# A change to a kernel

A Trainium2 kernel in Tile for eight cores. Each change is traced through the code before it is run; then its result is given, and at the end why.

## The kernel

This version passes the check below.

~~~python
import concourse.bass as bass
import concourse.tile as tile
from concourse import mybir
from concourse.masks import make_identity
from concourse.replica_groups import get_cc_xor_peer_info
BF = mybir.dt.bfloat16
F32 = mybir.dt.float32
AF = mybir.ActivationFunctionType
OP = mybir.AluOpType
AX = mybir.AxisListType
ET = mybir.EngineType
NE = 8
NH = 341
OFF = (0, 128, 213)
CUT = (0, 256, 384, 512)
OUT = ((0,), (1, 2))
def input_shard_spec():
    return {"x": (("core_a", "core_b"), None, None, None)}
def _popcount(info):
    return bin(info.peer_dma_mask).count("1")
def kernel(tc, ins, outs):
    nc = tc.nc
    out = outs[0][:, :, :, :]
    ins = {k: a[tuple(slice(None) for _ in a.shape)] for k, a in ins.items()}
    with (
        tc.sbuf_pool(name="const", bufs=1) as cp,
        tc.sbuf_pool(name="work", bufs=4) as wp,
        tc.manual_schedule(),
    ):
        _body(tc, nc, ins, out, cp, wp)
def _body(tc, nc, ins, out, cp, wp):
    def sb(name, shape, dt=BF):
        return cp.tile(shape, dt, name=name)
    def route(arm, to_rank):
        return get_cc_xor_peer_info(arm.logical, (arm.logical % 8) ^ to_rank, node_id_4=arm.node_id_4)
    def flat(a):
        return a.rearrange("p a b -> p (a b)")
    ps1 = tc.psum_pool(name="ps1", bufs=1)
    pp = ps1.__enter__()
    S = [pp.tile([128, 2, 512], F32, name=f"S{k}") for k in range(3)]
    K = [pp.tile([128, 512], F32, name=f"K{k}") for k in range(2)]
    KB = [k[:].bitcast(BF) for k in K]
    SB = [flat(k[:]).bitcast(BF) for k in S]
    xs = sb("xs", [128, 2, 512])
    ident = sb("ident", [128, 128])
    perm = sb("perm", [128, 128])
    wqk = sb("wqk", [16, 2, 128])
    bqc = sb("bqc", [16, 1])
    wv = sb("wv", [128, 128])
    gam = sb("gam", [128, 1])
    bvr = sb("bvr", [1, 128])
    pbr = sb("pbr", [1, 128])
    pbb = sb("pbb", [128, 128])
    tpb = [sb(f"tpb{i}", [128, 128], F32) for i in range(2)]
    tph = sb("tph", [128, 2, 128])
    qkvw = sb("qkvw", [128, 2, 512])
    brow = sb("brow", [8, 128])
    lb = sb("lb", [128, 32])
    pw = sb("pw", [128, 8, 128])
    rw = sb("rw", [8, 128])
    w1t = sb("w1t", [128, 2656])
    w3t = sb("w3t", [128, 2656])
    wtl = sb("wtl", [128, 2, 128])
    wtt = sb("wtt", [128, 2, 128])
    w2t = sb("w2t", [128, 3, 1024])
    ones = sb("ones", [1, 128])
    junk = sb("junk", [128, 512])
    eps5 = sb("eps5", [128, 1], F32)
    permf = sb("permf", [128, 128], F32)
    xin = ins["x"][0].rearrange("c h w -> c (h w)")
    nc.sync.dma_start(out=wqk[:, 1, :], in_=ins["L0_conv_Wk"])
    for arm in tc.SwitchCoreId([ET.SP], n=128):
        s = arm.logical % 2
        nc.sync.dma_start(out=xs[:, 0, :], in_=xin[:, 512 * s:512 * (s + 1)])
        nc.sync.dma_start(out=xs[:, 1, :], in_=xin[:, 512 * (1 - s):512 * (2 - s)])
    nc.scalar.dma_start(out=wqk[:, 0, :], in_=ins["L0_conv_Wq"])
    nc.scalar.dma_start(out=wv[:], in_=ins["L0_conv_Wv"])
    nc.scalar.preload_act_table_set("natural_log_exp_and_others")
    nc.scalar.dma_start(out=rw[:], in_=ins["L1_ffn_router_w"])
    nc.scalar.dma_start(out=lb[:], in_=ins["L1_attn_lunchbox"])
    nc.vector.memset(junk[:], 0.0)
    nc.vector.memset(ones[:], 1.0)
    nc.vector.memset(eps5[:], 1e-5)
    lno = [sb(f"lno{k}", [128, 258]) for k in range(2)]
    for k in range(2):
        nc.vector.memset(lno[k][:, 256:258], 0.0)
    make_identity(nc, ident[:])
    nc.gpsimd.dma_start(out=bqc[:], in_=ins["L0_conv_bq"].unsqueeze(1))
    nc.gpsimd.dma_start(out=gam[:], in_=ins["L0_conv_gamma"].unsqueeze(0).to_broadcast([128, 1]))
    nc.gpsimd.dma_start(out=bvr[:], in_=ins["L0_conv_bv"].unsqueeze(0))
    nc.gpsimd.dma_start(out=pbr[:], in_=ins["L1_attn_proj_b"].unsqueeze(0))
    for arm in tc.SwitchCoreId([ET.Pool], n=128):
        s = arm.logical % 2
        for qv in range(2):
            lo = 1024 * qv + 512 * s
            nc.gpsimd.dma_start(out=qkvw[:, qv, :], in_=ins["L1_attn_qkv_w"][:, lo:lo + 512])
            nc.gpsimd.dma_start(
                out=brow[4 * qv:4 * qv + 4, :],
                in_=ins["L1_attn_qkv_b"][lo:lo + 512].rearrange("(h d) -> h d", h=4),
            )
        for hf in range(2):
            nc.gpsimd.tensor_copy(
                out=perm[:, 64 * hf:64 * hf + 64], in_=ident[:, 64 * (hf ^ s):64 * (hf ^ s) + 64]
            )
    nc.gpsimd.tensor_copy(out=permf[:], in_=perm[:])
    nc.gpsimd.dma_start(out=pbb[:], in_=ins["L1_attn_proj_b"].unsqueeze(0).to_broadcast([128, 128]))
    w1f = ins["L1_ffn_w1"].rearrange("e h c -> (e h) c")
    w3f = ins["L1_ffn_w3"].rearrange("e h c -> (e h) c")
    w2f = ins["L1_ffn_w2"].rearrange("e c h -> (e c) h")
    for j in range(3):
        nc.sync.dma_start_transpose(out=w2t[:, j, :], in_=w2f[:, OFF[j]:OFF[j] + 128])
    nc.sync.dma_start_transpose(out=w1t[:], in_=w1f[0:2656, :])
    nc.sync.dma_start_transpose(out=w3t[:], in_=w3f[0:2656, :])
    nc.sync.dma_start(out=pw[:], in_=ins["L1_attn_proj_w"].rearrange("(j d) c -> d j c", j=8))
    nc.sync.dma_start(out=wtl[:, 0, :], in_=w1f[2600:2728, :])
    nc.sync.dma_start(out=wtl[:, 1, :], in_=w3f[2600:2728, :])
    lnp = [sb(f"lnp{k}", [128, 258]) for k in range(2)]
    NP = len(CUT) - 1
    ya = [sb(f"ya{g}", [128, 8, CUT[o[-1] + 1] - CUT[o[0]]]) for g, o in enumerate(OUT)]
    yo = [sb(f"yo{g}", [128, CUT[o[-1] + 1] - CUT[o[0]]]) for g, o in enumerate(OUT)]
    ccx = tc.collective(
        replica_groups=[list(range(8))], shared_outs=[lnp[0][:], lnp[1][:]] + [y[:] for y in ya], sems=2 + NP
    )
    cc = ccx.__enter__()
    def warm(n, ps, cols=128):
        for _ in range(n):
            nc.tensor.matmul(ps[:, 0:cols], junk[:, 0:128], junk[:, 0:cols], start=True, stop=True)
    a_sb = sb("a_sb", [128, 128])
    b_sb = sb("b_sb", [128, 1], F32)
    u = sb("u", [128, 512])
    wvt = sb("wvt", [128, 128])
    vt = sb("vt", [128, 8, 128])
    gamf = sb("gamf", [128, 1], F32)
    xres = sb("xres", [128, 512])
    warm(4, S[1][:, 1, :], 512)
    warm(2, S[1][:, 1, :])
    nc.tensor.matmul(S[2][:, 0, 0:128], wqk[:, 0, :], wqk[:, 1, :], start=True, stop=True)
    nc.vector.tensor_scalar(out=a_sb[:], in0=S[2][:, 0, 0:128], scalar1=0.25, scalar2=None, op0=OP.mult)
    warm(4, S[1][:, 1, :])
    nc.tensor.matmul(K[0][:, 0:1], wqk[:, 1, :], bqc[:], start=True, stop=True)
    nc.vector.tensor_scalar(out=b_sb[:], in0=K[0][:, 0:1], scalar1=0.25, scalar2=None, op0=OP.mult)
    nc.tensor.matmul(S[1][:, 0, 0:128], a_sb[:], xs[:, 0, 0:128], start=True, stop=True)
    nc.tensor.matmul(S[2][:, 0, 0:384], a_sb[:], xs[:, 0, 128:512], start=True, stop=True)
    nc.tensor.transpose(KB[1][:, 0:128], wv[:], ident[:])
    warm(2, S[0][:, 1, :])
    nc.vector.tensor_scalar(out=u[:, 0:128], in0=S[1][:, 0, 0:128], scalar1=b_sb[:], scalar2=None, op0=OP.add)
    nc.scalar.activation(out=u[:, 128:512], in_=S[2][:, 0, 0:384], func=AF.Identity, bias=b_sb[:])
    nc.vector.tensor_copy(out=wvt[:], in_=KB[1][:, 0:128])
    nc.vector.tensor_copy(out=gamf[:], in_=gam[:])
    rs = sb("rs", [128, 4], F32)
    nmax = sb("nmax", [128, 4], F32)
    rr = sb("rr", [128, 4], F32)
    t = sb("t", [128, 4, 128], F32)
    lnt = sb("lnt", [128, 4, 128])
    mv = sb("mv", [128, 4, 2], F32)
    st = sb("st", [128, 4, 6], F32)
    lv = sb("lv", [128, 4], F32)
    rstd = sb("rstd", [128, 4], F32)
    mv2 = sb("mv2", [128, 4, 2], F32)
    st2 = sb("st2", [128, 4, 6], F32)
    lv2 = sb("lv2", [128, 4], F32)
    rstd2 = sb("rstd2", [128, 4], F32)
    p = [sb(f"p{i}", [128, 1024]) for i in range(4)]
    pt = [sb(f"pt{i}", [128, 8, 128]) for i in range(4)]
    lsum = sb("lsum", [128, 1], F32)
    lsc = sb("lsc", [128, 1], F32)
    nmr = sb("nmr", [128, 4], F32)
    def scores(i):
        for b in range(2):
            nc.tensor.matmul(S[i % 3][:, b, :], u[:, 128 * i:128 * i + 128], xs[:, b, :], start=True, stop=True)
    def rowmax(i):
        nc.vector.tensor_reduce(
            out=nmax[:, i:i + 1], in_=flat(S[i % 3][:]), axis=AX.X, op=OP.max, negate=True
        )
    def expo(i):
        nc.scalar.activation(
            out=p[i][:], in_=flat(S[i % 3][:]), func=AF.Exp, bias=nmax[:, i:i + 1], accum_out=rs[:, i:i + 1]
        )
    def values(half):
        nc.tensor.matmul(
            K[1 - half][:], ones[:], bvr[:].unsqueeze(1).to_broadcast([1, 4, 128]), start=True, stop=False,
            skip_group_check=True,
        )
        for m in range(4):
            nc.tensor.matmul(
                K[1 - half][:, 128 * m:128 * m + 128], xs[:, half, 128 * m:128 * m + 128], wvt[:], start=False,
                stop=m == 3, skip_group_check=True,
            )
    def values_out(half):
        nc.scalar.activation(
            out=flat(vt[:, 4 * half:4 * half + 4, :]), in_=K[1 - half][:], func=AF.Copy, scale=gamf[:]
        )
    def ptrans(i, m0, m1, ps):
        for m in range(m0, m1):
            nc.tensor.transpose(ps[:, 128 * (m - m0):128 * (m - m0) + 128], p[i][:, 128 * m:128 * m + 128], ident[:])
    def pcopy(i, m0, m1, ps, eng):
        eng(out=flat(pt[i][:, m0:m1, :]), in_=ps[:, 0:128 * (m1 - m0)])
    def o_slot(i):
        return K[i % 2][:, 0:128]
    def attend(i):
        for m in range(8):
            nc.tensor.matmul(o_slot(i), pt[i][:, m, :], vt[:, m, :], start=m == 0, stop=m == 7)
    def recip(i):
        nc.vector.reciprocal(out=rr[:, i:i + 1], in_=rs[:, i:i + 1])
    def t_out(i):
        nc.vector.scalar_tensor_tensor(
            out=t[:, i, :], in0=o_slot(i), scalar=rr[:, i:i + 1], in1=xres[:, 128 * i:128 * i + 128],
            op0=OP.mult, op1=OP.add,
        )
    def bn(src, i, st, mv):
        nc.vector.bn_stats(out=st[:, i, :], in_=src[:, i, :])
    def ag(i, st, mv):
        nc.vector.bn_aggr(out=mv[:, i, :], in_=st[:, i, :])
    def root(i, mv, lv, rstd, n=1):
        j = i + n
        nc.scalar.activation(out=lv[:, i:j], in_=mv[:, i:j, 1], func=AF.Ln, bias=eps5[:])
        nc.scalar.activation(out=rstd[:, i:j], in_=lv[:, i:j], func=AF.Exp, scale=-0.5)
    def norm(dst, src, i, mv, rstd):
        nc.vector.tensor_scalar(
            out=dst[:, i, :], in0=src[:, i, :], scalar1=mv[:, i, 0:1], scalar2=rstd[:, i:i + 1],
            op0=OP.subtract, op1=OP.mult,
        )
    def norm_act(dst, src, i, mv, rstd):
        nc.scalar.activation(
            out=dst[:, i, :], in_=src[:, i, :], func=AF.Identity, scale=rstd[:, i:i + 1], bias=nmr[:, i:i + 1]
        )
    def shift(i, mv, rstd, n=1):
        nc.vector.scalar_tensor_tensor(
            out=nmr[:, i:i + n], in0=mv[:, i:i + n, 0], scalar=-1.0, in1=rstd[:, i:i + n], op0=OP.mult, op1=OP.mult
        )
    def lntrans(k):
        for q in range(2):
            nc.tensor.transpose(BB[2 * k][:, 128 * q:128 * q + 128], lnt[:, 2 * k + q, :], ident[:])
    def lnout(k):
        with nc.allow_low_precision(reason="the sum is an operand of a bf16 matmul"):
            nc.scalar.activation(
                out=lno[k][:, 0:256], in_=BB[2 * k][:, 0:256], func=AF.Copy, accum_out=lno[k][:, 256:257]
            )
    scores(0)
    values(0)
    scores(1)
    values(1)
    scores(2)
    rowmax(0)
    values_out(0)
    expo(0)
    rowmax(1)
    values_out(1)
    expo(1)
    scores(3)
    rowmax(2)
    ptrans(0, 0, 8, KB[1])
    for i in range(4):
        nc.tensor.transpose(KB[0][:, 128 * i:128 * i + 128], xs[:, 0, 128 * i:128 * i + 128], ident[:])
    expo(2)
    rowmax(3)
    expo(3)
    nc.vector.tensor_copy(out=xres[:], in_=KB[0][:, 0:512])
    ptrans(1, 0, 8, SB[1])
    pcopy(0, 0, 8, KB[1], nc.vector.tensor_copy)
    pcopy(1, 0, 8, SB[1], nc.vector.tensor_copy)
    ptrans(2, 0, 4, SB[2])
    ptrans(2, 4, 8, SB[2][:, 1024:2048])
    attend(0)
    pcopy(2, 0, 4, SB[2], nc.vector.tensor_copy)
    pcopy(2, 4, 8, SB[2][:, 1024:2048], nc.scalar.copy)
    nc.vector.reciprocal(out=rr[:], in_=rs[:])
    t_out(0)
    attend(1)
    ptrans(3, 0, 4, SB[0])
    ptrans(3, 4, 8, SB[1])
    pcopy(3, 0, 4, SB[0], nc.scalar.copy)
    nc.vector.tensor_reduce(out=lsum[:], in_=lb[:], axis=AX.X, op=OP.add)
    bn(t, 0, st, mv)
    t_out(1)
    pcopy(3, 4, 8, SB[1], nc.vector.tensor_copy)
    attend(2)
    attend(3)
    bn(t, 1, st, mv)
    ag(0, st, mv)
    t_out(2)
    ag(1, st, mv)
    root(0, mv, lv, rstd, 2)
    bn(t, 2, st, mv)
    t_out(3)
    ag(2, st, mv)
    root(2, mv, lv, rstd)
    bn(t, 3, st, mv)
    nc.vector.tensor_scalar(out=lsc[:], in0=lsum[:], scalar1=128.0 ** -0.5, scalar2=None, op0=OP.mult)
    ag(3, st, mv)
    norm(lnt, t, 0, mv, rstd)
    norm(lnt, t, 1, mv, rstd)
    root(3, mv, lv, rstd)
    norm(lnt, t, 2, mv, rstd)
    norm(lnt, t, 3, mv, rstd)
    ps1.__exit__(None, None, None)
    ps2 = tc.psum_pool(name="ps2", bufs=1, reuse_waits="tile")
    pq = ps2.__enter__()
    B = [pq.tile([128, 512], F32, name=f"B{k}") for k in range(8)]
    BB = [k[:].bitcast(BF) for k in B]
    nc.tensor.matmul(B[5][:, 0:8], brow[:], ident[0:8, 0:8], start=True, stop=True)
    nc.tensor.matmul(B[5][:, 8:16], rw[:], ident[0:8, 0:8], start=True, stop=True)
    def m_slot(h):
        return B[(6, 7, 4, 5)[h]][:, 0:128]
    def mix_start(h):
        if h < 2:
            nc.tensor.matmul(m_slot(h), ones[:], pbr[:], start=True, stop=False)
            nc.tensor.matmul(m_slot(h), permf[:], t[:, h, :], start=False, stop=False)
        elif h == 2:
            nc.tensor.matmul(m_slot(h), permf[:], tpb[0][:], start=True, stop=False)
        else:
            for p in range(2):
                nc.tensor.matmul(m_slot(h), perm[:], tph[:, p, :], start=p == 0, stop=False)
    for i in range(2):
        nc.gpsimd.tensor_tensor(out=tpb[i][:], in0=t[:, 2 + i, :], in1=pbb[:], op=OP.add)
    nc.gpsimd.tensor_copy(out=tph[:, 0, :], in_=tpb[1][:])
    nc.gpsimd.tensor_tensor(out=tph[:, 1, :], in0=tpb[1][:], in1=tph[:, 0, :], op=OP.subtract)
    mix_start(0)
    mix_start(1)
    mix_start(2)
    def proj_sum(j0, j1):
        for j in range(j0, j1):
            nc.tensor.matmul(B[5][:, 128:256], ident[:], pw[:, j, :], start=j == 0, stop=j == 7)
    proj_sum(0, 5)
    lntrans(0)
    proj_sum(5, 8)
    lnout(0)
    if True:
        def send():
            for arm in tc.SwitchCoreId([ET.Pool], n=128):
                r = route(arm, (arm.logical % 8) ^ 1)
                for k in range(2):
                    cc.remote_dma(
                        lnp[k][:], lno[k][:], remote_sem=cc.sems[k], pid=r.peer_pid,
                        routing_id=r.peer_routing_id, dma_engine_mask=r.peer_dma_mask,
                    )
        def receive(k):
            for arm in tc.SwitchCoreId([ET.Pool], n=128):
                r = route(arm, (arm.logical % 8) ^ 1)
                cc.wait_inc(cc.sems[k], _popcount(r), acquire=[lnp[k][:]])
        v = sb("v", [128, 4, 2, 2, 256])
        rwt = sb("rwt", [128, 8])
        bvh = sb("bvh", [128, 4], F32)
        bql = sb("bql", [128, 4], F32)
        g = sb("g", [128, 4], F32)
        qs = sb("qs", [128, 1])
        bvg = sb("bvg", [128, 4])
        pws = sb("pws", [128, 128])
        def vbank(sl, k, b):
            return B[((1, 3), (0, 2), (1, 3), (0, 2))[2 * sl + k][b]]
        def vproj(sl, k, heads=range(4)):
            src = (lno, lnp)[sl][k]
            for h in heads:
                nc.tensor.matmul(
                    vbank(sl, k, h // 2)[:, 256 * (h % 2):256 * (h % 2) + 256], qkvw[:, 1, 128 * h:128 * h + 128],
                    src[:, 0:256], start=True, stop=True,
                )
        def vout(sl, k, b, eng):
            eng(
                out=v[:, 2 * b:2 * b + 2, sl, k, :],
                in_=vbank(sl, k, b)[:, 0:512].rearrange("p (h n) -> p h n", h=2),
            )
        def qproj(src, i):
            for h in range(4):
                nc.tensor.matmul(
                    B[5][:, 16 + h:17 + h], qkvw[:, 0, 128 * h:128 * h + 128], src,
                    start=i + h == 0, stop=i == 2, skip_group_check=True,
                )
        for w in range(2):
            nc.tensor.transpose(BB[5][:, 512 + 128 * w:640 + 128 * w], wtl[:, w, :], ident[:])
        nc.vector.tensor_copy(out=flat(wtt[:]), in_=BB[5][:, 512:768])
        lntrans(1)
        lnout(1)
        send()
        vproj(0, 0)
        vout(0, 0, 0, nc.scalar.copy)
        nc.vector.tensor_copy(out=bvh[:], in_=B[5][:, 4:8])
        nc.vector.tensor_copy(out=rwt[:], in_=B[5][:, 8:16])
        nc.vector.tensor_scalar(
            out=bql[:], in0=B[5][:, 0:4], scalar1=lsc[:], scalar2=1024.0, op0=OP.mult, op1=OP.mult
        )
        nc.vector.tensor_copy(out=pws[:], in_=B[5][:, 128:256])
        with nc.allow_low_precision(reason="the sum is an operand of a bf16 matmul"):
            nc.vector.tensor_tensor(out=qs[:], in0=lno[0][:, 256:257], in1=lno[1][:, 256:257], op=OP.add)
        vout(0, 0, 1, nc.vector.tensor_copy)
        vproj(0, 1)
        qproj(qs[:], 0)
        vout(0, 1, 0, nc.scalar.copy)
        vout(0, 1, 1, nc.vector.tensor_copy)
        receive(0)
        qproj(lnp[0][:, 256:257], 1)
        vproj(1, 0, (0, 1))
        vout(1, 0, 0, nc.scalar.copy)
        receive(1)
        qproj(lnp[1][:, 256:257], 2)
        vproj(1, 1, (0, 1))
        vproj(1, 0, (2, 3))
        vproj(1, 1, (2, 3))
        nc.vector.scalar_tensor_tensor(
            out=g[:], in0=B[5][:, 16:20], scalar=lsc[:], in1=bql[:], op0=OP.mult, op1=OP.add
        )
        pg = [sb(f"pg{h}", [128, 8, 128]) for h in range(4)]
        def scale_proj(h, j0=0, j1=8):
            nc.vector.tensor_scalar(
                out=pg[h][:, j0:j1, :], in0=pw[:, j0:j1, :], scalar1=g[:, h:h + 1], scalar2=None, op0=OP.mult
            )
        nc.gpsimd.tensor_tensor(
            out=flat(pg[3][:]), in0=flat(pw[:]), in1=g[:, 3:4].to_broadcast([128, 1024]), op=OP.mult
        )
        nc.gpsimd.memset(w2t[0:43, 2, :], 0.0)
        scale_proj(0, 0, 4)
        scale_proj(0, 4, 8)
        nc.vector.tensor_tensor(out=bvg[:], in0=bvh[:], in1=g[:], op=OP.mult)
        for h in range(2):
            nc.scalar.copy(out=v[:, h, 1, 1, :], in_=vbank(1, 1, 0)[:, 256 * h:256 * h + 256])
        vout(1, 0, 1, nc.scalar.copy)
        scale_proj(1)
        scale_proj(2)
        vout(1, 1, 1, nc.scalar.copy)
        t2b = sb("t2b", [128, 4, 128])
        xn = sb("xn", [128, 4, 128])
        xt = sb("xt", [128, 2, 2, 256])
        def mix(h):
            vh = v[:, h].rearrange("d a b (p j) -> d (a b p) j", j=8)
            for j in range(8):
                nc.tensor.matmul(m_slot(h), vh[:, :, j], pg[h][:, j, :], start=False, stop=False)
            nc.tensor.matmul(
                m_slot(h), bvg[:, h:h + 1].to_broadcast([128, 128]), pws[:], start=False, stop=True
            )
        def stats(h):
            nc.vector.bn_stats(out=st2[:, h, :], in_=m_slot(h))
        def norm2(h):
            nc.vector.tensor_scalar(
                out=xn[:, h, :], in0=m_slot(h), scalar1=mv2[:, h, 0:1], scalar2=rstd2[:, h:h + 1],
                op0=OP.subtract, op1=OP.mult,
            )
        def plain(h):
            nc.scalar.copy(out=t2b[:, h, :], in_=m_slot(h))
        xp = (BB[0], BB[2])
        def xtrans(h):
            for kind, m in ((0, ident), (1, perm)):
                lo = 256 * kind + 128 * (h % 2)
                nc.tensor.transpose(xp[h // 2][:, lo:lo + 128], xn[:, h, :], m[:])
        mix_start(3)
        for h in range(4):
            mix(h)
        stats(0)
        ag(0, st2, mv2)
        root(0, mv2, lv2, rstd2)
        plain(0)
        stats(1)
        ag(1, st2, mv2)
        root(1, mv2, lv2, rstd2)
        plain(1)
        stats(2)
        norm2(0)
        ag(2, st2, mv2)
        root(2, mv2, lv2, rstd2)
        stats(3)
        ag(3, st2, mv2)
        root(3, mv2, lv2, rstd2)
        norm2(1)
        xtrans(0)
        warm(2, B[1], 512)
        norm2(2)
        xtrans(1)
        warm(1, B[1], 512)
        norm2(3)
        nc.scalar.preload_act_table_set("silu_and_others")
        plain(2)
        for kind in range(2):
            nc.vector.tensor_copy(out=xt[:, 0, kind, :], in_=xp[0][:, 256 * kind:256 * kind + 256])
        xtrans(2)
        xtrans(3)
        for kind in range(2):
            nc.vector.tensor_copy(out=xt[:, 1, kind, :], in_=xp[1][:, 256 * kind:256 * kind + 256])
        nc.vector.tensor_copy(out=t2b[:, 3, :], in_=m_slot(3))
        lg = B[3][:, 0:32].rearrange("p (i e) -> p i e", i=4)
        sg = sb("sg", [128, 24, 512])
        hh = sb("hh", [128, 24, 512])
        xe = [sb(f"xe{e}", [128, 512]) for e in range(NE)]
        def wchunk(wt, tail, c):
            e, j = divmod(c, 3)
            if e == NE - 1 and j == 2:
                return wtt[:, tail, :]
            return wt[:, e * NH + OFF[j]:e * NH + OFF[j] + 128]
        def up1_bank(c):
            return B[(0, 1, 2, 7, 3, 4, 0, 1, 2, 7, 3, 4)[c] if c < 12 else (2, 4)[c % 2]]
        def up1_half(c, k):
            nc.tensor.matmul(
                B[k][:, 256 * c:256 * c + 256], wchunk(w1t, 0, c), xt[:, k, 1, :], start=True, stop=True
            )
        def up1(c, mm=True, act=True):
            b = up1_bank(c)
            if mm:
                nc.tensor.matmul(b[:, :], wchunk(w1t, 0, c), xt[:, :, 1, :], start=True, stop=True)
            if act:
                nc.scalar.activation(out=sg[:, c, :], in_=b[:, :], func=AF.Silu)
        HP = (4, 9, 14, 18)
        def up3(c):
            b = B[(5, 0, 1)[c % 3]]
            nc.tensor.matmul(b[:, :], wchunk(w3t, 1, c), xe[c // 3][:], start=True, stop=True)
            if c in HP:
                h3 = wp.tile([128, 512], BF, name="h3")
                nc.scalar.copy(out=h3[:, :], in_=b[:, :])
                nc.gpsimd.tensor_tensor(out=hh[:, c, :], in0=sg[:, c, :], in1=h3[:, :], op=OP.mult)
            else:
                nc.vector.tensor_tensor(out=hh[:, c, :], in0=sg[:, c, :], in1=b[:, :], op=OP.mult)
        def y_ps(a):
            return B[(7, 3, 6)[a]][:, 0:CUT[a + 1] - CUT[a]]
        def residual(a):
            n = CUT[a + 1] - CUT[a]
            for q in range(n // 128):
                nc.tensor.matmul(
                    y_ps(a)[:, 128 * q:128 * q + 128], t2b[:, CUT[a] // 128 + q, :], perm[:], start=q == 0,
                    stop=False, skip_group_check=True,
                )
        def down(c, a):
            e, j = divmod(c, 3)
            nc.tensor.matmul(
                y_ps(a), w2t[:, j, 128 * e:128 * e + 128], hh[:, c, CUT[a]:CUT[a + 1]],
                start=False, stop=c == 23, skip_group_check=True,
            )
        for k in range(2):
            for i in (2 * k, 2 * k + 1):
                nc.tensor.matmul(
                    lg[:, i, :], xt[:, k, 0, 128 * (i % 2):128 * (i % 2) + 128], rwt[:], start=True, stop=True
                )
            for c in range(2):
                up1_half(c, k)
        def silu_half(c, k):
            nc.scalar.activation(
                out=sg[:, c, 256 * k:256 * k + 256], in_=B[k][:, 256 * c:256 * c + 256], func=AF.Silu
            )
        nc.scalar.activation(
            out=sg[:, 0:2, 0:256], in_=B[0][:].rearrange("h (c n) -> h c n", c=2), func=AF.Silu
        )
        silu_half(0, 1)
        m8 = sb("m8", [128, 4, 8], F32)
        for i in range(4):
            nc.vector.max(out=m8[:, i, :], in_=lg[:, i, :])
        ld = sb("ld", [128, 4, 8], F32)
        nc.vector.tensor_tensor(out=ld[:], in0=lg, in1=m8[:, :, 0:1].to_broadcast([128, 4, 8]), op=OP.subtract)
        sel = sb("sel", [128, 4, 8], F32)
        nc.vector.tensor_tensor(out=sel[:], in0=lg, in1=m8[:, :, 1:2].to_broadcast([128, 4, 8]), op=OP.is_ge)
        th = sb("th", [128, 4, 8], F32)
        nc.scalar.activation(out=th[:], in_=ld[:], func=AF.Tanh, scale=0.5)
        silu_half(1, 1)
        up1(2)
        up1(3)
        for c in range(4, 9):
            up1(c, act=False)
        rc = sb("rc", [128, 4, 8], F32)
        se9 = sb("se9", [128, 4, 8], F32)
        nc.vector.tensor_scalar(out=se9[:], in0=sel[:], scalar1=1e-9, scalar2=None, op0=OP.add)
        nc.vector.tensor_scalar(out=rc[:], in0=th[:], scalar1=-1.0, scalar2=1.0, op0=OP.mult, op1=OP.add)
        nc.vector.reciprocal(out=rc[:], in_=rc[:])
        ws = sb("ws", [128, 4, 8], F32)
        qz = sb("qz", [128, 4, 8], F32)
        nc.vector.scalar_tensor_tensor(
            out=qz[:], in0=rc[:], scalar=0.5, in1=se9[:], op0=OP.subtract, op1=OP.mult
        )
        nc.vector.scalar_tensor_tensor(
            out=ws[:], in0=rc[:], scalar=0.5, in1=sel[:], op0=OP.subtract, op1=OP.mult
        )
        zd = sb("zd", [128, 4], F32)
        nc.vector.tensor_reduce(out=zd[:], in_=qz[:], axis=AX.X, op=OP.add)
        nc.vector.reciprocal(out=zd[:], in_=zd[:])
        gtb = sb("gtb", [128, 4, 8])
        nc.vector.tensor_tensor(
            out=gtb[:], in0=ws[:], in1=zd[:].unsqueeze(2).to_broadcast([128, 4, 8]), op=OP.mult
        )
        def gates(e):
            for i in range(4):
                nc.tensor.matmul(
                    B[(6, 4)[e]][:, 128 * i:128 * i + 128], gtb[:, i, e:e + 1].to_broadcast([128, 128]), perm[:],
                    start=True, stop=True,
                )
        def gated(e, k0=0, k1=2):
            nc.vector.tensor_tensor(
                out=xe[e][:, 256 * k0:256 * k1].rearrange("c (a n) -> c a n", n=256), in0=xt[:, k0:k1, 1, :],
                in1=B[(6, 4)[e]][:, 256 * k0:256 * k1].rearrange("c (a n) -> c a n", n=256), op=OP.mult,
            )
        for i in range(4):
            nc.tensor.matmul(B[5][0:8, 128 * i:128 * i + 128], gtb[:, i, :], perm[:], start=True, stop=True)
        gT = sb("gT", [8, 512])
        gates(0)
        gated(0, 0, 1)
        gated(0, 1, 2)
        for c in range(4, 10):
            if c == 6:
                nc.scalar.copy(out=gT[:], in_=B[5][0:8, :])
            up1(c, mm=c == 9)
        up1(10, act=False)
        gates(1)
        gated(1)
        gb = [sb(f"gb{e}", [128, 512]) for e in range(NE)]
        for e in range(2, NE):
            nc.sync.dma_start(
                out=gb[e][:], in_=gT[e:e + 1, :].unsqueeze(1).to_broadcast([1, 128, 512])
            )
        def spread(e):
            nc.gpsimd.tensor_tensor(
                out=xe[e][:].rearrange("c (a n) -> c a n", a=2), in0=xt[:, :, 1, :],
                in1=gb[e][:].rearrange("c (a n) -> c a n", a=2), op=OP.mult,
            )
        spread(2)
        spread(3)
        LAG = 8
        EARLY = {3: ((0, 0),), 4: ((0, 1), (1, 0)), 5: ((1, 1), (2, 0)), 6: ((2, 1), (3, 0)), 7: ((3, 1),)}
        nb = 4
        n1 = 12
        residual(2)
        for c in range(24 + LAG):
            if c < 24:
                up3(c)
                if c == 2:
                    up1(11)
                if c in HP:
                    for e in ((4, 5), (6, 7), (), ())[HP.index(c)]:
                        spread(e)
                if c == 0:
                    up1(10, mm=False)
                while n1 < 24 and n1 - 9 < (4 if c in (2, 3) else min(c, 6 + (c - 6) * 10 / 15)):
                    up1(n1)
                    n1 += 1
            for k, a in EARLY.get(c, ()):
                for b in OUT[a]:
                    if k == 0 and b < 2:
                        residual(b)
                    down(k, b)
            if c >= 4 + LAG:
                k = c - LAG
                for _ in range(5 if k == 23 else 0):
                    down(nb, 1)
                    nb += 1
                down({18: 19, 19: 20, 20: 18}.get(k, k), 0)
            if c > 27:
                down(nb, 1)
                nb += 1
        for c in range(nb, 24):
            down(c, 1)
        for c in range(4, 24):
            down(c, 2)
        of = out.rearrange("b c h w -> c b (h w)").rearrange("c b (s n) -> c b s n", s=2)
        for g, pieces in enumerate(OUT):
            for a in pieces:
                lo = CUT[a] - CUT[pieces[0]]
                (nc.vector.tensor_copy if a == 2 else nc.scalar.copy)(
                    out=yo[g][:, lo:lo + CUT[a + 1] - CUT[a]], in_=y_ps(a)
                )
        for arm in tc.SwitchCoreId([ET.Pool, ET.SP], n=128):
            rank = arm.logical % 8
            for g, pieces in enumerate(OUT):
                lo, hi = CUT[pieces[0]], CUT[pieces[-1] + 1]
                if rank:
                    r = route(arm, 0)
                    for a in pieces:
                        cols = slice(CUT[a] - lo, CUT[a + 1] - lo)
                        cc.remote_dma(
                            ya[g][:, rank, cols], yo[g][:, cols], remote_sem=cc.sems[2 + a], pid=r.peer_pid,
                            routing_id=r.peer_routing_id, dma_engine_mask=r.peer_dma_mask,
                        )
                else:
                    total = sum(
                        _popcount(get_cc_xor_peer_info(arm.logical ^ q, q, node_id_4=arm.node_id_4))
                        for q in range(1, 8)
                    )
                    nc.sync.dma_start(out=of[:, 0, 0, lo:hi], in_=yo[g][:])
                    for a in pieces:
                        cc.wait_inc(cc.sems[2 + a], total, acquire=[ya[g][:]])
                    by = ya[g][:].rearrange("c (b s) n -> c b s n", s=2)
                    nc.sync.dma_start(out=of[:, :, 1, lo:hi], in_=by[:, :, 1, :])
                    nc.sync.dma_start(out=of[:, 1:4, 0, lo:hi], in_=by[:, 1:4, 0, :])
        ccx.__exit__(None, None, None)
        ps2.__exit__(None, None, None)
~~~

## The check

Each version is built for the chip and then run in the instruction-level simulator with its race detector on. The run must end, and the outputs must be finite and agree with the reference within bounds. A version can fail by a data race, a semaphore race, a deadlock, NaN or inf, wrong values, a read of memory that it has not written, or a refusal by the build. The simulator fills memory that was never written with NaN and refuses most reads of bytes that still belong to an earlier tile. Tile gives a tile its slot at its first write; tiles of one tag take their slots in the order in which the code first writes them, while other ready work may be reordered; a deadlock over slots is found when the kernel is built. The race detector takes semaphore waits and drains, with what follows from them, as order. Queue order serves between TensorE's matmuls and transposes, except in the row-tile case below; on another engine it does not order a compute instruction's write after an earlier compute instruction's read, whatever the distance. It also counts as data races, when nothing orders them, two engines on one PSUM bank and 32-partition quadrant, reads included; two matmuls from different row tiles of one tiling mode into one bank and quadrant; and two Pool instructions in which different Q7 cores both read or both write the same 16 partitions, the cores being counted from each operand's start partition. A wait on an engine's compute instruction covers its earlier compute instructions. Most reads of SBUF or PSUM bytes last written under another tensor's name are refused, padding included.

## Change 1, to the kernel above

~~~diff
--- before.py
+++ after.py
@@ -44,6 +44,7 @@
     xs = sb("xs", [128, 2, 512])
     ident = sb("ident", [128, 128])
     perm = sb("perm", [128, 128])
+    perm2 = sb("perm2", [128, 128])
     wqk = sb("wqk", [16, 2, 128])
     bqc = sb("bqc", [16, 1])
     wv = sb("wv", [128, 128])
@@ -54,7 +55,8 @@
     tpb = [sb(f"tpb{i}", [128, 128], F32) for i in range(2)]
     tph = sb("tph", [128, 2, 128])
     qkvw = sb("qkvw", [128, 2, 512])
-    brow = sb("brow", [8, 128])
+    brow = sb("brow", [16, 128])
+    sel8 = sb("sel8", [16, 8])
     lb = sb("lb", [128, 32])
     pw = sb("pw", [128, 8, 128])
     rw = sb("rw", [8, 128])
@@ -71,8 +73,11 @@
     nc.sync.dma_start(out=wqk[:, 1, :], in_=ins["L0_conv_Wk"])
     for arm in tc.SwitchCoreId([ET.SP], n=128):
         s = arm.logical % 2
-        nc.sync.dma_start(out=xs[:, 0, :], in_=xin[:, 512 * s:512 * (s + 1)])
-        nc.sync.dma_start(out=xs[:, 1, :], in_=xin[:, 512 * (1 - s):512 * (2 - s)])
+        for o in range(2):
+            nc.sync.dma_start(
+                out=xs[:, o, :].rearrange("c (a n) -> c a n", a=2),
+                in_=xin.rearrange("c (a s n) -> c a s n", a=2, s=2)[:, :, s ^ o, :],
+            )
     nc.scalar.dma_start(out=wqk[:, 0, :], in_=ins["L0_conv_Wq"])
     nc.scalar.dma_start(out=wv[:], in_=ins["L0_conv_Wv"])
     nc.scalar.preload_act_table_set("natural_log_exp_and_others")
@@ -88,20 +93,24 @@
     nc.gpsimd.dma_start(out=bqc[:], in_=ins["L0_conv_bq"].unsqueeze(1))
     nc.gpsimd.dma_start(out=gam[:], in_=ins["L0_conv_gamma"].unsqueeze(0).to_broadcast([128, 1]))
     nc.gpsimd.dma_start(out=bvr[:], in_=ins["L0_conv_bv"].unsqueeze(0))
+    nc.gpsimd.dma_start(out=brow[:], in_=ins["L1_attn_qkv_b"].rearrange("(h d) -> h d", d=128))
     nc.gpsimd.dma_start(out=pbr[:], in_=ins["L1_attn_proj_b"].unsqueeze(0))
     for arm in tc.SwitchCoreId([ET.Pool], n=128):
         s = arm.logical % 2
         for qv in range(2):
-            lo = 1024 * qv + 512 * s
-            nc.gpsimd.dma_start(out=qkvw[:, qv, :], in_=ins["L1_attn_qkv_w"][:, lo:lo + 512])
+            part = slice(1024 * qv, 1024 * qv + 1024)
             nc.gpsimd.dma_start(
-                out=brow[4 * qv:4 * qv + 4, :],
-                in_=ins["L1_attn_qkv_b"][lo:lo + 512].rearrange("(h d) -> h d", h=4),
-            )
-        for hf in range(2):
-            nc.gpsimd.tensor_copy(
-                out=perm[:, 64 * hf:64 * hf + 64], in_=ident[:, 64 * (hf ^ s):64 * (hf ^ s) + 64]
-            )
+                out=qkvw[:, qv, :].rearrange("c (a n) -> c a n", a=2),
+                in_=ins["L1_attn_qkv_w"][:, part].rearrange("c (a s n) -> c a s n", a=2, s=2)[:, :, s, :],
+            )
+        nc.gpsimd.tensor_copy(
+            out=sel8[:].rearrange("p (g h) -> p g h", h=2),
+            in_=ident[0:16, 0:16].rearrange("p (g s h) -> p g s h", s=2, h=2)[:, :, s, :],
+        )
+        for m, k in enumerate((s, 2 + s, 1 - s, 3 - s)):
+            km, kk = slice(32 * m, 32 * m + 32), slice(32 * k, 32 * k + 32)
+            nc.gpsimd.tensor_copy(out=perm[:, km], in_=ident[:, kk])
+            nc.gpsimd.tensor_copy(out=perm2[:, kk], in_=ident[:, km])
     nc.gpsimd.tensor_copy(out=permf[:], in_=perm[:])
     nc.gpsimd.dma_start(out=pbb[:], in_=ins["L1_attn_proj_b"].unsqueeze(0).to_broadcast([128, 128]))
     w1f = ins["L1_ffn_w1"].rearrange("e h c -> (e h) c")
@@ -117,7 +126,6 @@
     lnp = [sb(f"lnp{k}", [128, 258]) for k in range(2)]
     NP = len(CUT) - 1
     ya = [sb(f"ya{g}", [128, 8, CUT[o[-1] + 1] - CUT[o[0]]]) for g, o in enumerate(OUT)]
-    yo = [sb(f"yo{g}", [128, CUT[o[-1] + 1] - CUT[o[0]]]) for g, o in enumerate(OUT)]
     ccx = tc.collective(
         replica_groups=[list(range(8))], shared_outs=[lnp[0][:], lnp[1][:]] + [y[:] for y in ya], sems=2 + NP
     )
@@ -298,7 +306,7 @@
     pq = ps2.__enter__()
     B = [pq.tile([128, 512], F32, name=f"B{k}") for k in range(8)]
     BB = [k[:].bitcast(BF) for k in B]
-    nc.tensor.matmul(B[5][:, 0:8], brow[:], ident[0:8, 0:8], start=True, stop=True)
+    nc.tensor.matmul(B[5][:, 0:8], brow[:], sel8[:], start=True, stop=True)
     nc.tensor.matmul(B[5][:, 8:16], rw[:], ident[0:8, 0:8], start=True, stop=True)
     def m_slot(h):
         return B[(6, 7, 4, 5)[h]][:, 0:128]
@@ -438,7 +446,7 @@
             nc.scalar.copy(out=t2b[:, h, :], in_=m_slot(h))
         xp = (BB[0], BB[2])
         def xtrans(h):
-            for kind, m in ((0, ident), (1, perm)):
+            for kind, m in ((0, ident), (1, perm2)):
                 lo = 256 * kind + 128 * (h % 2)
                 nc.tensor.transpose(xp[h // 2][:, lo:lo + 128], xn[:, h, :], m[:])
         mix_start(3)
@@ -512,7 +520,7 @@
             n = CUT[a + 1] - CUT[a]
             for q in range(n // 128):
                 nc.tensor.matmul(
-                    y_ps(a)[:, 128 * q:128 * q + 128], t2b[:, CUT[a] // 128 + q, :], perm[:], start=q == 0,
+                    y_ps(a)[:, 128 * q:128 * q + 128], t2b[:, CUT[a] // 128 + q, :], perm2[:], start=q == 0,
                     stop=False, skip_group_check=True,
                 )
         def down(c, a):
@@ -573,7 +581,7 @@
         def gates(e):
             for i in range(4):
                 nc.tensor.matmul(
-                    B[(6, 4)[e]][:, 128 * i:128 * i + 128], gtb[:, i, e:e + 1].to_broadcast([128, 128]), perm[:],
+                    B[(6, 4)[e]][:, 128 * i:128 * i + 128], gtb[:, i, e:e + 1].to_broadcast([128, 128]), perm2[:],
                     start=True, stop=True,
                 )
         def gated(e, k0=0, k1=2):
@@ -582,7 +590,7 @@
                 in1=B[(6, 4)[e]][:, 256 * k0:256 * k1].rearrange("c (a n) -> c a n", n=256), op=OP.mult,
             )
         for i in range(4):
-            nc.tensor.matmul(B[5][0:8, 128 * i:128 * i + 128], gtb[:, i, :], perm[:], start=True, stop=True)
+            nc.tensor.matmul(B[5][0:8, 128 * i:128 * i + 128], gtb[:, i, :], perm2[:], start=True, stop=True)
         gT = sb("gT", [8, 512])
         gates(0)
         gated(0, 0, 1)
@@ -642,12 +650,12 @@
             down(c, 1)
         for c in range(4, 24):
             down(c, 2)
-        of = out.rearrange("b c h w -> c b (h w)").rearrange("c b (s n) -> c b s n", s=2)
+        of = out.rearrange("b c h w -> c b (h w)")
         for g, pieces in enumerate(OUT):
             for a in pieces:
                 lo = CUT[a] - CUT[pieces[0]]
                 (nc.vector.tensor_copy if a == 2 else nc.scalar.copy)(
-                    out=yo[g][:, lo:lo + CUT[a + 1] - CUT[a]], in_=y_ps(a)
+                    out=ya[g][:, 0, lo:lo + CUT[a + 1] - CUT[a]], in_=y_ps(a)
                 )
         for arm in tc.SwitchCoreId([ET.Pool, ET.SP], n=128):
             rank = arm.logical % 8
@@ -658,7 +666,7 @@
                     for a in pieces:
                         cols = slice(CUT[a] - lo, CUT[a + 1] - lo)
                         cc.remote_dma(
-                            ya[g][:, rank, cols], yo[g][:, cols], remote_sem=cc.sems[2 + a], pid=r.peer_pid,
+                            ya[g][:, rank, cols], ya[g][:, 0, cols], remote_sem=cc.sems[2 + a], pid=r.peer_pid,
                             routing_id=r.peer_routing_id, dma_engine_mask=r.peer_dma_mask,
                         )
                 else:
@@ -666,11 +674,10 @@
                         _popcount(get_cc_xor_peer_info(arm.logical ^ q, q, node_id_4=arm.node_id_4))
                         for q in range(1, 8)
                     )
-                    nc.sync.dma_start(out=of[:, 0, 0, lo:hi], in_=yo[g][:])
                     for a in pieces:
                         cc.wait_inc(cc.sems[2 + a], total, acquire=[ya[g][:]])
-                    by = ya[g][:].rearrange("c (b s) n -> c b s n", s=2)
-                    nc.sync.dma_start(out=of[:, :, 1, lo:hi], in_=by[:, :, 1, :])
-                    nc.sync.dma_start(out=of[:, 1:4, 0, lo:hi], in_=by[:, 1:4, 0, :])
+                    nc.sync.dma_start(
+                        out=of[:, :, 2 * lo:2 * hi], in_=ya[g][:].rearrange("c (b s) n -> c b (s n)", s=2)
+                    )
         ccx.__exit__(None, None, None)
         ps2.__exit__(None, None, None)
~~~

### Trace

1. The diff, hunk by hunk.
 - Tiles: adds `perm2` [128,128] and `sel8` [16,8]; `brow` grows from 8 to 16 rows.
 - `xs` loads: each half is now two 256-token runs instead of one 512-token run.
 - `brow` is loaded whole, outside the arms. `qkvw` takes two 256-column runs per q/v. `sel8`, `perm` and `perm2` are built from `ident` on Pool.
 - `yo` is removed.
 - The B[5][:, 0:8] matmul uses `sel8` in place of `ident[0:8, 0:8]`.
 - `xtrans`, `residual`, `gates` and the gT matmul use `perm2`; `mix_start` keeps `perm` and `permf`.
 - Output: results go to `ya[g][:, 0, ...]`, remote sends read from there, and rank 0 stores each group with one DMA.

2. Token ownership. `xin.rearrange("c (a s n) -> c a s n", a=2, s=2)[:, :, s ^ o, :]` has n=256 and shape [128,2,256], matching the destination `c (a n)`. For s=0, o=0 the tokens are 0..255 and 512..767. For s=1, o=0 they are 256..511 and 768..1023. With o=1 the index is 1-s, so the complement is loaded. All 1024 `xs` columns are written under that name before use.

3. Does the first layer depend on key order? `scores` takes columns from `xs[:, b, :]`, while `values` builds rows from `xs[:, half, 128m...]` in the same order. Softmax and its sum do not care about order. Queries and `xres` both come from `xs[:, 0, :]`. Local tile i is therefore token block 2s+i for i<2, and 4+2s+(i-2) for i=2,3. This closes.

4. Heads. A mixed output row is head*128+p, fed by tokens 8p+j (`"d a b (p j) -> d (a b p) j"`). Local slot h must thus be the head whose number equals the token block: 2s, 2s+1, 4+2s, 5+2s. The new `qkvw` slice picks columns 512a+256s+n, which are heads 4a+2s and 4a+2s+1, giving exactly that list. Source and destination are both [128,2,256].

5. Biases. `brow` row r is the 128-value block r of `qkv_b`. In `sel8`, column 2g+h is `ident` column 4g+2s+h. For s=1: g=0 gives rows 2,3; g=1 gives 6,7; g=2 gives 10,11; g=3 gives 14,15. Columns 0:4 are the q biases of heads 2,3,6,7, and columns 4:8 the v biases of the same heads. `bql` reads 0:4 and `bvh` reads 4:8, as required. The contraction is 16 rows on both operands, both starting at partition 0.
 Is `qkv_b` 2048 long, so that the rearrange yields 16 rows? The old code addressed at most 1536+512=2048, as q and then v. The declared shape is not printed; the printed use fits 2048, though a longer input would make the DMA shapes disagree.

6. Permutation. Position in `v` is sl, k, then 32 rows each. Own k=0 holds tokens from 256s, which is global 32-row block s. Own k=1 holds 512+256s, block 2+s. Peer blocks are 1-s and 3-s. The tuple `(s, 2 + s, 1 - s, 3 - s)` agrees. The peer is rank^1, so its s is flipped and its `lno[k]` holds just those tokens.
 For s=0 the map is 0,2,1,3, its own inverse. For s=1 it is 1,3,0,2, a four-cycle, so direction matters.

7. Direction of each use. `perm[:, km] = ident[:, kk]` gives perm[global, local]=1. `mix_start` computes lhsT.T @ rhs, so row `local` receives t[global], in both the `permf` and `perm` forms. This is right for all four heads.
 `perm2[:, kk] = ident[:, km]` gives perm2[local, global]=1. In `residual`, out[c, j] sums t2b[m, c]·perm2[m, j], landing in global order. `gates` and gT work alike on `gtb` rows, which are local because lg comes from the kind-0 (`ident`) transpose.

8. `xtrans` kind 1: does a non-symmetric operand come out inverted? The Trainium skill's TensorE page gives a transpose as in.T @ identity, so out[c, j] = xn[local(j), c], the wanted order. The four blocks cover every column of `perm` and `perm2`, so no byte stays unwritten. No old `perm` use needing the inverse remains: the uses left are `mix_start(3)` and the copy to `permf`.

9. Pool ordering of the new copies. All operands start at partition 0, and each Q7 core works on its own 16 partitions, so different cores do not share a partition group. `sel8` uses partitions 0..15 only. `ident` is produced earlier by `make_identity`, and the readers on PE get Tile's dependency waits. GpSimd touches only SBUF here. The old 2-byte-dtype PSUM restriction is not involved.

10. Removed `yo`. The writers are now `nc.scalar.copy` (pieces 0, 1) and `nc.vector.tensor_copy` (piece 2) into `ya[g][:, 0, ...]`. Group 0 has columns 0:256; group 1 has 0:128 and 128:256. Slot 0 is complete before it is stored.
 Does a remote write meet slot 0 on rank 0? Senders write `ya[g][:, rank, cols]` with rank 1..7 only, so the bytes are disjoint. On a sender, slot 0 of its own `ya` is read and nobody writes it remotely, as all routes go to rank 0.

11. Order on rank 0. `cc.wait_inc(..., acquire=[ya[g][:]])` covers slot 0 as well. Tile tracks the local ACT and DVE writes by tile access, so the later store has either a direct dependency on them or one through the acquire. Semaphore indices 2+a, totals and the number of sends are unchanged. For group 1 both waits, on sems 3 and 4, stand before the store. Removing the early `yo` store removes no wait needed elsewhere.
 Whether the builder objects to a local write into a shared output is not printed; no printed line forbids it.

12. Store shapes. `of[:, :, 2 * lo:2 * hi]` is [128,4,512] for both groups. The source `c (b s) n -> c b (s n)` is contiguous: slot stride 256, run 256. Group 0 maps rank 2b+s, column n to token 256s+n; group 1 maps it to 512+256s+n. Both equal the ownership in step 2. Dim 0 alone carries the partitions.

13. Growth is small: `perm2` and the padded `sel8` against 1 KiB per partition freed from `yo`. New loop names (`m`, `k`, `o`, `km`, `kk`) shadow nothing used later by closure.

14. Weighing. The token, head, bias and permutation maps agree for both values of s, including the non-involutive s=1 case. The riskiest new access is rank 0's store of slot 0 of `ya`; it closes on the disjoint destination `ya[g][:, rank, cols]` and on the acquire over the whole tile. What remains is unseen: the length of `qkv_b` and the builder's treatment of shared outputs. The forecast is a pass.

Verdict before the run: it passes the check (chance of passing: 86 in 100).

### Result

The version passed the check.

## Why change 1 passed

A near version read memory that it had not written, or went out of bounds:

~~~text
concourse.bass_interp.WorkerFailure: Worker process crashed during simulation: 1 (exit code 1), 2 (exit code 1), 3 (exit code 1), 4 (exit code 1), 5 (exit code 1), 6 (exit code 1), 7 (exit code 1), 8 (exit code 1)
Worker 1 raised ValueError: brow_125: access pattern [[256, 2], [1, 256]] at element offset 0, with 2-byte elements, spans bytes [0, 512) of each partition, counted from the tensor's first byte there, but the tensor's bytes there are [0, 256). On trn2 a run past the end does not wrap into the next partition: it lands on whatever is allocated after the tensor in the same one. Keep the access inside the tensor, or allocate one tensor that covers the whole range
[cut]
~~~

From that version to this one:

~~~diff
--- before.py
+++ after.py
@@ -56,5 +56,6 @@
     tph = sb("tph", [128, 2, 128])
     qkvw = sb("qkvw", [128, 2, 512])
-    brow = sb("brow", [8, 128])
+    brow = sb("brow", [16, 128])
+    sel8 = sb("sel8", [16, 8])
     lb = sb("lb", [128, 32])
     pw = sb("pw", [128, 8, 128])
@@ -93,4 +94,5 @@
     nc.gpsimd.dma_start(out=gam[:], in_=ins["L0_conv_gamma"].unsqueeze(0).to_broadcast([128, 1]))
     nc.gpsimd.dma_start(out=bvr[:], in_=ins["L0_conv_bv"].unsqueeze(0))
+    nc.gpsimd.dma_start(out=brow[:], in_=ins["L1_attn_qkv_b"].rearrange("(h d) -> h d", d=128))
     nc.gpsimd.dma_start(out=pbr[:], in_=ins["L1_attn_proj_b"].unsqueeze(0))
     for arm in tc.SwitchCoreId([ET.Pool], n=128):
@@ -102,8 +104,8 @@
                 in_=ins["L1_attn_qkv_w"][:, part].rearrange("c (a s n) -> c a s n", a=2, s=2)[:, :, s, :],
             )
-            nc.gpsimd.dma_start(
-                out=brow[4 * qv:4 * qv + 4, :].rearrange("(a h) d -> a h d", a=2),
-                in_=ins["L1_attn_qkv_b"][part].rearrange("(a s h d) -> s a h d", a=2, s=2, h=2)[s],
-            )
+        nc.gpsimd.tensor_copy(
+            out=sel8[:].rearrange("p (g h) -> p g h", h=2),
+            in_=ident[0:16, 0:16].rearrange("p (g s h) -> p g s h", s=2, h=2)[:, :, s, :],
+        )
         for m, k in enumerate((s, 2 + s, 1 - s, 3 - s)):
             km, kk = slice(32 * m, 32 * m + 32), slice(32 * k, 32 * k + 32)
@@ -305,5 +307,5 @@
     B = [pq.tile([128, 512], F32, name=f"B{k}") for k in range(8)]
     BB = [k[:].bitcast(BF) for k in B]
-    nc.tensor.matmul(B[5][:, 0:8], brow[:], ident[0:8, 0:8], start=True, stop=True)
+    nc.tensor.matmul(B[5][:, 0:8], brow[:], sel8[:], start=True, stop=True)
     nc.tensor.matmul(B[5][:, 8:16], rw[:], ident[0:8, 0:8], start=True, stop=True)
     def m_slot(h):
~~~

The bias load is where the near version broke. The two-run token split gives each core heads 2s, 2s+1, 4+2s and 5+2s, so its bias rows lie in two separate pairs for q and two for v. The near version fetched them with a destination view `brow[4 * qv:4 * qv + 4, :].rearrange("(a h) d -> a h d", a=2)`. There dim 0 is `a`, and `h` steps one whole 128-element row. An SBUF access takes its partitions from dim 0 only, as the Trainium skill's SBUF and DMA pages state, so `h` ran on along the same partition. The message shows it: `[[256, 2], [1, 256]]` at 2 bytes spans 512 bytes where `brow` has 256.

The passing version loads all sixteen rows with `nc.gpsimd.dma_start(out=brow[:], ...)`, whose dim 0 is the partition. It picks rows in the matmul with `sel8`, whose split `p (g h)` divides only the free dimension. For s=1 its eight columns select rows 2, 3, 6, 7, 10, 11, 14, 15. The other new views, `c (a n)` on `xs` and `qkvw` and `c (b s) n` on `ya`, also split only the free side, so dim 0 stays the partition.

On a chip. No chip run of this version is shown, and a pass in the simulator leaves that open.

The trace in hindsight. The forecast was right. Step 5 decided it: it recounts the `sel8` rows correctly and finds sixteen contraction rows on both operands. It never says why loading whole rows matters, namely that a later dim of an SBUF destination does not move to another partition; step 12 applies "Dim 0 alone carries the partitions" only to the store. Step 11 left the builder's view of a local write into a shared output open, and step 5 the length of `qkv_b`; the pass settles both for the check. Step 11's tracking of slot 0 rests on general Tile behaviour.

To carry over. When a change regroups rows of an SBUF tile for a DMA, check that the view splits only free dimensions: a split of the partition axis whose later dim steps whole rows runs past the row's end in the same partition.
